# A change to a kernel

A Trainium2 kernel in raw Bass. Each change is traced through the code before it is run; then its result is given, and at the end why.

## The inputs

From the reference program:

~~~python
kernel_name = 'mk_dlrm_tower_d1_rec_r8_31a26a'
~~~

The reference program's inputs, by name, type and shape:

~~~text
r_dense: float32 [2048, 128]
ids: int32 [2048, 26]
tbl_0: float32 [12500, 128]
tbl_1: float32 [12500, 128]
tbl_2: float32 [1000, 128]
tbl_3: float32 [1250, 128]
tbl_4: float32 [12500, 128]
tbl_5: float32 [12500, 128]
tbl_6: float32 [1000, 128]
tbl_7: float32 [1000, 128]
tbl_8: float32 [1250, 128]
tbl_9: float32 [12500, 128]
tbl_10: float32 [1000, 128]
tbl_11: float32 [125000, 128]
tbl_12: float32 [12500, 128]
tbl_13: float32 [12500, 128]
tbl_14: float32 [1250, 128]
tbl_15: float32 [12500, 128]
tbl_16: float32 [1000, 128]
tbl_17: float32 [12500, 128]
tbl_18: float32 [1250, 128]
tbl_19: float32 [1000, 128]
tbl_20: float32 [1000, 128]
tbl_21: float32 [1000, 128]
tbl_22: float32 [1000, 128]
tbl_23: float32 [1000, 128]
tbl_24: float32 [1000, 128]
tbl_25: float32 [1000, 128]
W_top1: float32 [479, 512]
b_top1: float32 [512]
W_top2: float32 [512, 256]
b_top2: float32 [256]
W_top3: float32 [256, 1]
~~~

## The kernel

This version passes the check below. Lines that stand in the diff are not repeated here, as marked.

~~~python
from contextlib import ExitStack
import concourse.bass as bass
from concourse import mybir
F32 = mybir.dt.float32
F32R = mybir.dt.float32r
F16 = mybir.dt.float16
I32 = mybir.dt.int32
U32 = mybir.dt.uint32
ALU = mybir.AluOpType
# ... lines 10 to 15 stand in the diff
def plan(table_rows):
    nt = len(table_rows)
    least = min(table_rows)
    small = [f for f in range(nt) if table_rows[f] == least]
    onehot = sorted(small[-(ONEHOT - 1):] + small[:1])
    runs = []
    for n in range(nt + 1):
        if n - 1 in onehot:
            continue
        if runs and runs[-1][-1] == n - 1 and len(runs[-1]) < MAX_ROUND:
            runs[-1].append(n)
        else:
            runs.append([n])
    return onehot, runs
def pair_weight_pieces(nv, half, per_chunk):
    def triu(n, m):
        return n * nv - n * (n + 1) // 2 + m - n - 1
    pieces = []
    for m in range(nv - 1):
        pieces.append((triu(m, m + 1), min(half, nv - 1 - m), m // per_chunk, m % per_chunk * half, 1))
    for n in range(half):
        m = nv - half + n
        while m < nv:
            cnt = min(nv - m, per_chunk - m % per_chunk)
            pieces.append((triu(n, m), cnt, m // per_chunk, m % per_chunk * half + n + nv - m - 1, half - 1))
            m += cnt
    return pieces
def dlrm_tower(nc, r_dense, ids, tables, W1, b1, W2, b2, W3, out):
    B, NT = ids.shape
    D = r_dense.shape[1]
    F1, F2 = W1.shape[1], W2.shape[1]
    NV = NT + 1
    HALF = (NV - 1) // 2
    PAIRS = NV * HALF
    TILES = B // P
    UNITS = TILES // 2
    Q = 2 * P
    NJ, NI = 4, P // 4
    HI = NI // 2
    F1C, F2C = F1 // P, F2 // P
    PC = -(-PAIRS // P)
    MC = NV // PC
    KP = MC * HALF
    WIDE = NV + HALF
    onehot, rounds = plan([t.shape[0] for t in tables])
    NR = len(rounds)
    flat = [n for r in rounds for n in r]
    place = {n: i for i, n in enumerate(flat)}
    V = tables[onehot[0]].shape[0]
    CH = 8
    VP = V // CH
    assert VP * CH == V and VP <= P and V <= 2048 and D == P and UNITS % 2 == 0 and NR % 2 == 1
    assert NV % 2 == 1 and MC * PC == NV and KP <= P and HI * NV <= 512
    w1_pieces = pair_weight_pieces(NV, HALF, MC)
    SHUFFLED = 16 * NJ * PC
# ... lines 71 to 76 stand in the diff
            return ctx.enter_context(nc.sbuf_tensor(name, shape, dt))
        def psum(name, shape, dt):
            return ctx.enter_context(nc.psum_tensor(name, shape, dt))
        def sem(name):
            return ctx.enter_context(nc.semaphore(name))
        T = sb("T", [P, 2, Q, NV], F32)
        tab_hi = sb("tab_hi", [P, ONEHOT, CH, D], F32R)
        tab_lo = sb("tab_lo", [P, ONEHOT, CH, D], F32R)
        hot = sb("hot", [P, 2, CH, Q], F32R)
        rows = sb("rows", [P, 2, len(flat), D], F32)
        gram = sb("gram", [P, NV, Q // NJ], F32)
        pairs = sb("pairs", [P, 2, PC, Q], F32)
        w1 = sb("w1", [P, PC + 1, F1], F32)
        w2 = sb("w2", [P, F1C, F2], F32)
        w3 = sb("w3", [P, F2C], F32)
        bias1 = sb("bias1", [P, F1C], F32)
        bias2 = sb("bias2", [P, F2C], F32)
        h1 = sb("h1", [P, F1C, Q], F32)
        h2 = sb("h2", [P, F2C, 2, P], F32)
# ... lines 96 to 119 stand in the diff
        shuffled = [sem(f"shuffled{i}") for i in range(2)]
        dots_last_stored = [sem(f"dots_last_stored{l}") for l in range(2)]
        shuffled_last = [sem(f"shuffled_last{l}") for l in range(2)]
        stored = sem("stored")
# ... lines 124 to 140 stand in the diff
        look_free = sem("look_free")
        gram_done = sem("gram_done")
        gram_free = sem("gram_free")
        l1_done = sem("l1_done")
        h1_ready = sem("h1_ready")
        l2_done = sem("l2_done")
        h2_ready = sem("h2_ready")
        l3_done = sem("l3_done")
        y_ready = sem("y_ready")
        ids_v = ids.rearrange("(p t) f -> p t f", p=P)
        dense_v = r_dense.rearrange("(p t) d -> p t d", p=P)
        T_tile = [[T[:, par].rearrange("p (j l i) n -> p l n j i", j=NJ, l=2)[:, l] for l in range(2)]
                  for par in range(2)]
        QJ = Q // NJ
        def tile_of(it, a, l):
            return 4 * it + 2 * a + l
        def ids_bank(u):
            banks = [mlp_ps[:, 0].rearrange("p f q -> p (f q)"), mlp_ps[:, 1].rearrange("p f q -> p (f q)"),
                     look_ps[:, 0], look_ps[:, 1]]
            return banks[u // 2][:, u % 2 * Q:(u % 2 + 1) * Q]
        turns = [[("turn", l, r) for r in range(NR)] for l in range(2)]
        looks = [("look", k) for k in range(ONEHOT)]
        EARLY = ONEHOT // 2
        START = looks[:EARLY] + turns[0] + looks[EARLY:]
        SECOND = [turns[1][0], looks[NR], turns[1][1], turns[1][2], *looks[NR + 1:ONEHOT - 1], *turns[1][3:],
                  looks[ONEHOT - 1]]
# ... lines 167 to 186 stand in the diff
        @block.sync
        def _(sp):
            def load_idx(it, a, l):
                t, s = tile_of(it, a, l), (2 * a + l) % 4
                sp.dma_start(idx[:, s, :], ids_v[:, bass.ds(t, 1), :].rearrange("p a f -> p (a f)")
                             ).then_inc(idx_landed[s], 16)
            def load_dense(it, a, l):
                t = tile_of(it, a, l)
                sp.dma_start(rows[:, l, place[0], :], dense_v[:, bass.ds(t, 1), :].rearrange("p a d -> p (a d)")
                             ).then_inc(dense_landed[l], 16)
            def load_raw(k):
                if k >= RAWS:
                    sp.wait_ge(lo_ready, k - RAWS + 1)
                sp.dma_start(raw[k % RAWS], tables[onehot[k]].rearrange("(p c) d -> p (c d)", c=CH)
                             ).then_inc(raw_landed[k % RAWS], 16)
            def load_weights():
                for w_row, cnt, c, r, step in w1_pieces:
                    sp.dma_start(w1[r:r + step * (cnt - 1) + 1:step, c, :], W1[w_row:w_row + cnt, :]
                                 ).then_inc(weights_landed, 16)
                sp.dma_start(w1[:, PC, :], W1[PAIRS:PAIRS + D, :]).then_inc(weights_landed, 16)
                sp.dma_start(w2[:], W2.rearrange("(c p) f -> p c f", p=P)).then_inc(weights_landed, 16)
                with nc.allow_non_contiguous_dma(reason="a few hundred words"):
# ... lines 209 to 215 stand in the diff
                    if not last:
                        sp.wait_ge(turned, 2 * NR + NR * (tile_of(it, a, l) + 1))
                        load_dense(it, a + 1, l)
                        if l == 0:
                            load_idx(it, a + 1, 1)
                    if l == 0 and weights:
                        load_weights()
                if last:
                    for l in range(2):
                        shuffle_last(l)
                    return
                sp.wait_ge(gram_free, 2 + 4 * (2 * it + a + 1))
                rows_v = dots[a % 2].rearrange("j (m n i) -> (j m) n i", m=NI, n=WIDE)
                sp.dma_start(rows_v[:, 0:NV, :], gram[:]).then_inc(dots_stored, 16)
                sp.dma_start(rows_v[:, NV:WIDE, :], gram[:, 0:HALF]).then_inc(dots_stored, 16)
                sp.wait_ge(dots_stored, 32 * (2 * it + a + 1))
                for c in range(PC):
                    first, step = MC * c * WIDE + MC * c + 1, WIDE + 1
                    for j in range(NJ):
                        src = dots[a % 2, j, first * QJ:(first + MC * step) * QJ].rearrange("(m x) -> m x", m=MC)
                        sp.dma_start(pairs[0:KP, a % 2, c, j * QJ:(j + 1) * QJ],
                                     src[:, 0:HALF * QJ].rearrange("m (k i) -> m k i", i=QJ)
                                     ).then_inc(shuffled[a % 2], 16)
            def shuffle_last(l):
                sp.wait_ge(gram_free, 2 + 2 * (TILES - 1 + l))
                dst = dots_last[l, 0:NV].rearrange("m n (j i) -> j m n i", j=NJ)
                for j in range(NJ):
                    sp.dma_start(dst[j], gram_last[l][32 * j:32 * j + NV]).then_inc(dots_last_stored[l], 16)
                sp.wait_ge(dots_last_stored[l], 16 * NJ)
                flat_dots = dots_last[l].rearrange("m n s -> (m n s)")
                for c in range(PC):
                    first, step = MC * c * WIDE + MC * c + 1, WIDE + 1
                    src = flat_dots[first * P:(first + MC * step) * P].rearrange("(m x) -> m x", m=MC)
                    sp.dma_start(pairs[0:KP, 1, c, l * P:(l + 1) * P],
                                 src[:, 0:HALF * P].rearrange("m (k s) -> m k s", s=P)
# ... lines 251 to 268 stand in the diff
        @block.gpsimd
        def _(pool):
            nc.gpsimd.memset(ident[:], 0.0).then_inc(ident_zero, 1)
            pool.wait_ge(ident_zero, 1)
            nc.gpsimd.affine_select(out=ident[:], in_=ident[:], compare_op=ALU.not_equal, fill=1.0, base=0,
# ... lines 274 to 282 stand in the diff
                pool.wait_ge(turned, NR * (t + 1))
                pool.sem_inc(tiles_begun, 1)
                for r in range(NR):
                    for n in rounds[r]:
                        if n == 0:
                            continue
                        pool.indirect_dma_start(
                            rows[:, l, place[n], :], None, tables[n - 1],
                            bass.IndirectOffsetOnAxis(ap=idx[:, s, n - 1:n].bitcast(U32), axis=0),
                        ).then_inc(rows_landed[l][r], 16)
            with pool.Fori(0, UNITS // 2) as it:
                for a in range(2):
                    for l in range(2):
# ... lines 296 to 310 stand in the diff
                    dve.wait_ge(hi_ready, k - 1)
                nc.vector.tensor_scalar(top[k % 2].bitcast(I32), raw[k % RAWS].bitcast(I32), -(1 << LOW_BITS), None,
                                        ALU.bitwise_and).then_inc(top_ready, 1)
# ... lines 314 to 326 stand in the diff
                for h in range(2):
                    dve.wait_ge(gram_done, 2 * tile_of(it, a, l) + h + 1)
                    i0 = l * NI + h * HI
                    nc.vector.tensor_copy(
                        gram[:, :, i0:i0 + HI],
                        gram_ps[:, h, 0:HI * NV].rearrange("p (i n) -> p n i", n=NV)).then_inc(gram_free, 1)
            def gram_last_out(l):
                for h in range(2):
                    dve.wait_ge(gram_done, 2 * (TILES - 2 + l) + h + 1)
                    dots_v = gram_ps[:, h, 0:HI * NV].rearrange("p (i n) -> p n i", n=NV)
# ... lines 337 to 389 stand in the diff
                act.wait_ge(l1_done, 2 * (2 * it + a) + half + 1)
                for f in range(half * F1C // 2, (half + 1) * F1C // 2):
                    nc.scalar.activation(h1[:, f], mlp_ps[:, half, f % 2], ACT.Relu, bias=bias1[:, f:f + 1]
                                         ).then_inc(h1_ready, 1)
            def h2_out(it, a):
                act.wait_ge(l2_done, 2 * it + a + 1)
                for f in range(F2C):
                    nc.scalar.activation(h2[:, f].rearrange("p l (j i) -> p j l i", j=NJ),
                                         mlp_ps[:, 0, f].rearrange("p (j l i) -> p j l i", j=NJ, l=2),
                                         ACT.Relu, bias=bias2[:, f:f + 1]
                                         ).then_inc(h2_ready, 1)
            def y_out(it, a):
                act.wait_ge(l3_done, 2 * it + a + 1)
                nc.scalar.copy(y[:, bass.ds(tile_of(it, a, 0), 2)], mlp_ps[:, 1, 0, 0:2]).then_inc(y_ready, 1)
            def unit(it, a, order, layer1=True, layer2=True):
                for r in range(NR):
                    if order is ORDER:
                        turn_out(it, a, 0, r, r + 1, order)
                        if layer2 and r == NR - 2:
# ... lines 409 to 433 stand in the diff
                unit(it, 0, ORDER)
                unit(it, 1, ORDER)
            end = UNITS // 2 - 1
            unit(end, 0, ORDER)
            turn_out(end, 1, 0, 0, NR - 1, LAST)
            h2_out(end, -1)
# ... lines 440 to 452 stand in the diff
                    for f in range(half * F1C // 2, (half + 1) * F1C // 2):
                        nc.scalar.activation(h1[:, f, l * P:(l + 1) * P], last_l1(l, f), ACT.Relu,
                                             bias=bias1[:, f:f + 1]).then_inc(h1_ready, 1)
                act.wait_ge(l2_done, UNITS + l)
                for f in range(F2C):
                    nc.scalar.activation(h2[:, f, l], last_l2(l, f), ACT.Relu, bias=bias2[:, f:f + 1]
                                         ).then_inc(h2_ready, 1)
                act.wait_ge(l3_done, UNITS + l)
                nc.scalar.copy(y[:, TILES - 2 + l:TILES - 1 + l], last_l3(l)).then_inc(y_ready, 1)
# ... lines 462 to 486 stand in the diff
                use = 2 * it + a + 1
                for r in range(first_round, end_round):
                    if 0 in rounds[r]:
# ... lines 490 to 502 stand in the diff
                        for j in range(NJ):
                            q = (j * 2 + l) * NI + h * HI + i
                            mm = pe.matmul(gram_ps[32 * j:32 * j + NV, h, i * NV:(i + 1) * NV],
                                           T[:, a % 2, q, :], T[:, a % 2, q, 0:NV], start=True, stop=True)
                    mm.then_inc(gram_done, 1)
            def layer1(it, a, first, end):
                for i in range(first, end):
                    f, c = i // (PC + 1), i % (PC + 1)
                    if i == 0:
                        pe.wait_ge(weights_landed, WEIGHTS)
                        pe.wait_ge(shuffled[a % 2], SHUFFLED * (it + a // 2 + 1))
                    kk = P if c == PC else KP
                    rhs = T[:, a % 2, :, 0] if c == PC else pairs[:kk, a % 2, c]
                    mm = pe.matmul(mlp_ps[:, f * 2 // F1C, f % 2], w1[:kk, c, f * P:(f + 1) * P], rhs,
                                   start=(c == 0), stop=(c == PC))
                    if c == PC and f % 2 == 1:
                        mm.then_inc(l1_done, 1)
            def layer2(it, a, first, end):
                for i in range(first, end):
                    f, c = i // F1C, i % F1C
                    if i == 0:
                        pe.wait_ge(h1_ready, F1C * (2 * it + a + 1))
                    mm = pe.matmul(mlp_ps[:, 0, f], w2[:, c, f * P:(f + 1) * P], h1[:, c],
                                   start=(c == 0), stop=(c == F1C - 1))
                    if i == F2C * F1C - 1:
                        mm.then_inc(l2_done, 1)
            def layer3(it, a):
                pe.wait_ge(h2_ready, F2C * (2 * it + a + 1))
                for l in range(2):
                    for c in range(F2C):
                        mm = pe.matmul(mlp_ps[:, 1, 0, l:l + 1], h2[:, c, l], w3[:, c:c + 1],
                                       start=(c == 0), stop=(c == F2C - 1))
                mm.then_inc(l3_done, 1)
            def unit(it, a, order, mlp1=True, mlp2=True):
                def look(k):
                    lookup(it, a + 1, k, order, (it, a))
                for r in range(NR):
                    if order is ORDER:
                        turn(it, a, 0, r, r + 1, order)
                        if mlp2 and r < NR - 1:
                            layer2(it, a - 2, L2_CUT[r], L2_CUT[r + 1])
                        if mlp2 and r == NR - 1:
                            layer3(it, a - 2)
                        look(r)
                if order is ORDER:
                    products(it, a, 0, turns[0][-1], order)
                else:
                    products(it, a, 0, START[-1], START)
                    for r in range(NR):
                        look(r)
                for r in range(NR):
                    turn(it, a, 1, r, r + 1, order)
                    if mlp1:
                        layer1(it, a - 1, L1_CUT[r], L1_CUT[r + 1])
                    if r == 0:
                        look(NR)
                    if r == 2:
                        for k in range(NR + 1, ONEHOT - 1):
                            look(k)
                products(it, a, 1, turns[1][-1], order)
                look(ONEHOT - 1)
            L2_CUT = [r * F2C * F1C // (NR - 1) for r in range(NR)]
            L1_CUT = [r * F1C * (PC + 1) // NR for r in range(NR + 1)]
            pe.wait_ge(ident_ready, 1)
            pe.wait_ge(ids_hot_ready, 3)
            for t in range(TILES):
                mm = pe.transpose(ids_bank(t // 2)[:, (t % 2) * P:(t % 2 + 1) * P],
# ... lines 570 to 579 stand in the diff
                lookup(0, 0, k, START, (0, 0))
            unit(0, 0, FIRST, mlp1=False, mlp2=False)
            unit(0, 1, ORDER, mlp2=False)
            with pe.Fori(1, UNITS // 2 - 1) as it:
                unit(it, 0, ORDER)
                unit(it, 1, ORDER)
            end = UNITS // 2 - 1
            unit(end, 0, ORDER)
            for r in range(NR - 1):
                turn(end, 1, 0, r, r + 1, LAST)
                layer2(end, -1, L2_CUT[r], L2_CUT[r + 1])
            turn(end, 1, 0, NR - 1, NR, LAST)
# ... lines 592 to 606 stand in the diff
                dense = T[:, 1].rearrange("p (j l i) n -> p l j i n", j=NJ, l=2)[:, l, :, :, 0]
                for f in range(F1C):
                    for c in range(PC + 1):
                        kk = P if c == PC else KP
                        mm = pe.matmul(last_l1(l, f), w1[:kk, c, f * P:(f + 1) * P],
                                       dense if c == PC else pairs[:kk, 1, c, l * P:(l + 1) * P],
                                       start=(c == 0), stop=(c == PC))
                    if f % 2 == 1:
                        mm.then_inc(l1_done, 1)
                for f in range(F2C):
                    for c in range(F1C):
                        if f == 0:
                            pe.wait_ge(h1_ready, F1C * (UNITS - 1 + l) + c + 1)
                        mm = pe.matmul(last_l2(l, f), w2[:, c, f * P:(f + 1) * P], h1[:, c, l * P:(l + 1) * P],
                                       start=(c == 0), stop=(c == F1C - 1))
                mm.then_inc(l2_done, 1)
                pe.wait_ge(h2_ready, F2C * (UNITS + l))
                for c in range(F2C):
                    mm = pe.matmul(last_l3(l), h2[:, c, l], w3[:, c:c + 1], start=(c == 0), stop=(c == F2C - 1))
                mm.then_inc(l3_done, 1)
_INS = ['r_dense', 'ids'] + [f'tbl_{i}' for i in range(26)] + ['W_top1', 'b_top1', 'W_top2', 'b_top2', 'W_top3']
def kernel(**inputs):
    import numpy as _np
    import concourse.bacc as _bacc
    from concourse import mybir as _mybir
    from concourse.bass_utils import run_bass_kernel_spmd as _run
    nc = _bacc.Bacc("TRN2", target_bir_lowering=False, num_devices=1)
    arrays, args = {}, []
    for name in _INS:
        a = _np.ascontiguousarray(inputs[name])
        arrays[f"in_{name}_dram"] = a
        args.append(nc.dram_tensor(f"in_{name}_dram", a.shape, _mybir.dt.from_np(a.dtype), kind="ExternalInput").ap())
    out = nc.dram_tensor("out_0_dram", (inputs['r_dense'].shape[0], 1), _mybir.dt.float32, kind="ExternalOutput").ap()
    dlrm_tower(nc, args[0], args[1], args[2:28], *args[28:33], out)
    r = _run(nc, [arrays], core_ids=[0])
    return r.results[0]["out_0_dram"]
~~~

## The check

Each version is built for the chip and then run in the instruction-level simulator with its race detector on. The run must end, and the outputs must be finite and agree with the reference within bounds. A version can fail by a data race, a semaphore race, a deadlock, NaN or inf, wrong values, a read of memory that it has not written, or a refusal by the build. The simulator fills memory that was never written with NaN and refuses most reads of bytes that still belong to an earlier tile.

## Change 1, to the kernel above

~~~diff
--- before.py
+++ after.py
@@ -10,6 +10,7 @@
 ACT = mybir.ActivationFunctionType
 P = 128
 ONEHOT = 8
+RING = 4
 RAWS = 4
 MAX_ROUND = 4
 LOW_BITS = 12
@@ -71,6 +72,7 @@
     SHUFFLED_LAST = 16 * PC
     WEIGHTS = 16 * (len(w1_pieces) + 5)
     dots = nc.dram_tensor("dots", (2, NJ, NI * WIDE * Q // NJ), F32, kind="Internal").ap()
+    ids_rows = nc.dram_tensor("ids_rows", (UNITS, ONEHOT, Q), F16, kind="Internal").ap()
     dots_last = nc.dram_tensor("dots_last", (2, NV + 1, WIDE, P), F32, kind="Internal").ap()
     with ExitStack() as ctx:
         def sb(name, shape, dt):
@@ -96,24 +98,26 @@
         y = sb("y", [P, TILES], F32)
         ids_all = sb("ids_all", [P, TILES, NT], I32)
         ids_hot = sb("ids_hot", [P, ONEHOT * (TILES - 1) + P], F32)
-        ids_t = sb("ids_t", [P, UNITS + 1, Q], F16)
+        ids_near = sb("ids_near", [P, 2, ONEHOT, Q], F16)
         idx = sb("idx", [P, 4, NT], I32)
         ident = sb("ident", [P, P], F32)
         row_no = sb("row_no", [P, CH], F32)
-        pick = sb("pick", [P, ONEHOT, P], F16)
         stage = T[:, 1].rearrange("p q n -> p (q n)")
         raw = [stage[:VP, i * CH * D:(i + 1) * CH * D] for i in range(RAWS)]
         top = [stage[:VP, (RAWS + i) * CH * D:(RAWS + i + 1) * CH * D] for i in range(2)]
+        ids_t = pairs[:].rearrange("p a c q -> p (a c q)").bitcast(F16)[0:ONEHOT, 0:UNITS * Q].rearrange(
+            "p (u q) -> p u q", u=UNITS)
         gram_last = [rows[:, l].rearrange("p n d -> p (n d)")[:, 0:WIDE * NI].rearrange(
             "p (n i) -> p n i", n=WIDE) for l in range(2)]
-        look_ps = psum("look_ps", [P, 2, 512], F32)
-        ids_ps = psum("ids_ps", [P, 2, 512], F32)
+        look_ps = psum("look_ps", [P, RING, 512], F32)
         gram_ps = psum("gram_ps", [P, 2, 512], F32)
         mlp_ps = psum("mlp_ps", [P, 2, 2, Q], F32)
         idx_landed = [sem(f"idx_landed{i}") for i in range(4)]
         dense_landed = [sem(f"dense_landed{i}") for i in range(2)]
         rows_landed = [[sem(f"rows_landed{i}_{r}") for r in range(NR)] for i in range(2)]
         ids_landed = sem("ids_landed")
+        ids_rows_stored = sem("ids_rows_stored")
+        ids_near_landed = [sem(f"ids_near_landed{i}") for i in range(2)]
         raw_landed = [sem(f"raw_landed{i}") for i in range(RAWS)]
         weights_landed = sem("weights_landed")
         dots_stored = sem("dots_stored")
@@ -124,17 +128,13 @@
         tiles_begun = sem("tiles_begun")
         ident_zero = sem("ident_zero")
         ident_ready = sem("ident_ready")
-        pick_zero = sem("pick_zero")
-        pick_ready = sem("pick_ready")
         row_no_ready = sem("row_no_ready")
         ids_hot_ready = sem("ids_hot_ready")
-        ids_t_zero = sem("ids_t_zero")
         ids_turned = sem("ids_turned")
         ids_t_ready = sem("ids_t_ready")
         top_ready = sem("top_ready")
         hi_ready = sem("hi_ready")
         lo_ready = sem("lo_ready")
-        ids_spread = sem("ids_spread")
         hot_ready = sem("hot_ready")
         hot_looked = sem("hot_looked")
         turned = sem("turned")
@@ -167,20 +167,20 @@
         FIRST = looks[:NR] + SECOND
         ORDER = [key for r in range(NR) for key in (turns[0][r], looks[r])] + SECOND
         LAST = turns[0] + turns[1]
-        assert len(START) + len(FIRST) == ONEHOT + len(ORDER) and len(ORDER) % 2 == 0 and ONEHOT % 2 == 0
+        assert len(START) + len(FIRST) == ONEHOT + len(ORDER) and 2 * len(ORDER) % RING == 0 and ONEHOT % 2 == 0
         def use_of(it, a, key, order):
             if order is START:
                 return START.index(key)
             if order is FIRST:
                 return len(START) + FIRST.index(key)
             return ONEHOT + len(ORDER) * (2 * it + a) + order.index(key)
-        def bank_of(key, order):
-            return use_of(0, 0, key, order) % 2
+        def bank_of(a, key, order):
+            return use_of(0, a, key, order) % RING
         def last_l1(l, f):
             bank = (mlp_ps[:, f // 2].rearrange("p f q -> p (f q)") if l == 0 else look_ps[:, f // 2])
             return bank[:, f % 2 * P:(f % 2 + 1) * P]
         def last_l2(l, f):
-            return ids_ps[:, l, f * P:(f + 1) * P]
+            return look_ps[:, 2 + l, f * P:(f + 1) * P]
         def last_l3(l):
             return last_l1(l, 0)[:, 0:1]
         block = ctx.enter_context(nc.Block())
@@ -209,7 +209,13 @@
                     sp.dma_start(w3[:], W3.rearrange("(c p) o -> p (c o)", p=P)).then_inc(weights_landed, 16)
                     sp.dma_start(bias1[:], b1.rearrange("(c p) -> p c", p=P)).then_inc(weights_landed, 16)
                     sp.dma_start(bias2[:], b2.rearrange("(c p) -> p c", p=P)).then_inc(weights_landed, 16)
-            def unit(it, a, last=False, weights=False):
+            def load_ids_near(it, a):
+                sp.dma_start(ids_near[:, a % 2], ids_rows[bass.ds(2 * it + a, 1)].rearrange("u k q -> u (k q)")
+                             .to_broadcast([P, ONEHOT * Q])).then_inc(ids_near_landed[a % 2], 16)
+            def unit(it, a, last=False, weights=False, ids_ahead=True):
+                if ids_ahead:
+                    sp.wait_ge(hot_ready, ONEHOT * (2 * it + a + 1))
+                    load_ids_near(it, a + 2)
                 if not last:
                     load_idx(it, a + 1, 0)
                 for l in range(2):
@@ -251,18 +257,25 @@
                                  ).then_inc(shuffled_last[l], 16)
             load_idx(0, 0, 0)
             sp.dma_start(ids_all[:], ids_v).then_inc(ids_landed, 16)
-            load_raw(0)
-            load_raw(1)
+            for k in range(RAWS):
+                load_raw(k)
             load_idx(0, 0, 1)
+            sp.wait_ge(ids_t_ready, UNITS)
+            sp.dma_start(ids_rows.rearrange("u k q -> k u q"), ids_t).then_inc(ids_rows_stored, 16)
             load_dense(0, 0, 0)
             load_dense(0, 0, 1)
-            for k in range(2, ONEHOT):
+            sp.wait_ge(ids_rows_stored, 16)
+            load_ids_near(0, 0)
+            load_ids_near(0, 1)
+            for k in range(RAWS, ONEHOT):
                 load_raw(k)
             unit(0, 0, weights=True)
-            with sp.Fori(0, UNITS // 2 - 1) as it:
+            unit(0, 1)
+            with sp.Fori(1, UNITS // 2 - 1) as it:
+                unit(it, 0)
                 unit(it, 1)
-                unit(it, 2)
-            unit(UNITS // 2 - 1, 1, last=True)
+            unit(UNITS // 2 - 1, 0, ids_ahead=False)
+            unit(UNITS // 2 - 1, 1, last=True, ids_ahead=False)
             sp.wait_ge(y_ready, UNITS + 1)
             sp.dma_start(out.rearrange("(p t) o -> p (t o)", p=P), y[:]).then_inc(stored, 16)
             sp.wait_ge(stored, 16)
@@ -274,9 +287,6 @@
                                     pattern=[[-1, P]], channel_multiplier=1).then_inc(ident_ready, 1)
             nc.gpsimd.iota(row_no[:], pattern=[[1, CH]], base=0, channel_multiplier=CH,
                            allow_small_or_imprecise_dtypes=True).then_inc(row_no_ready, 1)
-            pool.wait_ge(pick_zero, 1)
-            nc.gpsimd.affine_select(out=pick[:], in_=pick[:], compare_op=ALU.not_equal, fill=1.0, base=0,
-                                    pattern=[[-1, ONEHOT], [0, P]], channel_multiplier=1).then_inc(pick_ready, 1)
             def gather(it, a, l):
                 t, s = tile_of(it, a, l), (2 * a + l) % 4
                 pool.wait_ge(idx_landed[s], 16 * (it + (2 * a + l) // 4 + 1))
@@ -296,15 +306,13 @@
                         gather(it, a, l)
         @block.vector
         def _(dve):
-            nc.vector.memset(pick[:], 0.0).then_inc(pick_zero, 1)
-            for h in range(2):
-                nc.vector.memset(gram_ps[:, h, :], 0.0).then_inc(gram_free, 1)
-            nc.vector.memset(ids_t[:], 0.0).then_inc(ids_t_zero, 1)
             nc.vector.memset(ids_hot[:, ONEHOT * TILES:], 0.0).then_inc(ids_hot_ready, 1)
             dve.wait_ge(ids_landed, 16)
             ids_hot_v = ids_hot[:, 0:ONEHOT * TILES].rearrange("p (t k) -> p t k", k=ONEHOT)
             nc.vector.tensor_copy(ids_hot_v[:, :, 0:1], ids_all[:, :, onehot[0]:onehot[0] + 1]).then_inc(ids_hot_ready, 1)
             nc.vector.tensor_copy(ids_hot_v[:, :, 1:], ids_all[:, :, onehot[1]:onehot[-1] + 1]).then_inc(ids_hot_ready, 1)
+            for h in range(2):
+                nc.vector.memset(gram_ps[:, h, :], 0.0).then_inc(gram_free, 1)
             def split(k):
                 dve.wait_ge(raw_landed[k % RAWS], 16 * (k // RAWS + 1))
                 if k >= 2:
@@ -314,13 +322,15 @@
                 dve.wait_ge(top_ready, k + 1)
                 nc.vector.tensor_tensor(tab_lo[:VP, k].rearrange("p c d -> p (c d)"), raw[k % RAWS], top[k % 2],
                                         ALU.subtract).then_inc(lo_ready, 1)
-            def compare(g, k):
-                dve.wait_ge(ids_spread, g + 1)
+            def compare(it, a, k):
+                g = ONEHOT * (2 * it + a) + k
+                dve.wait_ge(ids_near_landed[a % 2], 16 * (it + a // 2 + 1))
                 if not (isinstance(g, int) and g < 2):
                     dve.wait_ge(hot_looked, g - 1)
-                nc.vector.tensor_tensor(
-                    hot[:VP, k % 2], ids_ps[:VP, k % 2, 0:Q].unsqueeze(1).to_broadcast([VP, CH, Q]),
-                    row_no[:VP, :].unsqueeze(2).to_broadcast([VP, CH, Q]), ALU.is_equal).then_inc(hot_ready, 1)
+                for c in range(CH):
+                    eq = nc.vector.tensor_scalar(hot[:VP, k % 2, c], ids_near[:VP, a % 2, k], row_no[:VP, c:c + 1],
+                                                 None, ALU.is_equal)
+                eq.then_inc(hot_ready, 1)
             def gram_out(it, a, l):
                 if l == 0 and not (isinstance(it, int) and (it, a) == (0, 0)):
                     dve.wait_ge(dots_stored, 32 * (2 * it + a))
@@ -337,53 +347,55 @@
                     nc.vector.tensor_copy(gram_last[l][:, 0:NV, h * HI:(h + 1) * HI], dots_v)
                     nc.vector.tensor_copy(gram_last[l][:, NV:WIDE, h * HI:(h + 1) * HI], dots_v[:, 0:HALF]
                                           ).then_inc(gram_free, 1)
-            def unit(it, a):
-                g = ONEHOT * (2 * it + a + 1)
+            def unit(it, a, ahead=True):
                 for k in range(2, NR + 2):
-                    compare(g + k, k)
+                    compare(it, a + 1, k)
                 gram_out(it, a, 0)
-                for k in range(NR + 2, ONEHOT + 1):
-                    compare(g + k, k)
+                for k in range(NR + 2, ONEHOT):
+                    compare(it, a + 1, k)
+                if ahead:
+                    compare(it, a + 2, 0)
                 gram_out(it, a, 1)
-                compare(g + ONEHOT + 1, ONEHOT + 1)
-            split(0)
-            split(1)
+                if ahead:
+                    compare(it, a + 2, 1)
+            for k in range(RAWS):
+                split(k)
             dve.wait_ge(row_no_ready, 1)
-            compare(0, 0)
-            compare(1, 1)
-            for k in range(2, ONEHOT):
-                split(k)
-                compare(k, k)
-            compare(ONEHOT, 0)
-            compare(ONEHOT + 1, 1)
+            for k in range(ONEHOT):
+                if k + RAWS < ONEHOT:
+                    split(k + RAWS)
+                compare(0, 0, k)
+            compare(0, 1, 0)
+            compare(0, 1, 1)
             unit(0, 0)
-            with dve.Fori(0, UNITS // 2 - 1) as it:
+            unit(0, 1)
+            with dve.Fori(1, UNITS // 2 - 1) as it:
+                unit(it, 0)
                 unit(it, 1)
-                unit(it, 2)
+            unit(UNITS // 2 - 1, 0, ahead=False)
             for l in range(2):
                 gram_last_out(l)
         @block.scalar
         def _(act):
-            nc.scalar.nop().then_inc(look_free, 2)
-            act.wait_ge(ids_t_zero, 1)
-            ids_t_v = ids_t[:].rearrange("p u (j l i) -> p u l j i", j=NJ, l=2)
+            nc.scalar.nop().then_inc(look_free, RING)
+            ids_t_v = ids_t.rearrange("p u (j l i) -> p u l j i", j=NJ, l=2)
             for u in range(UNITS):
                 act.wait_ge(ids_turned, u // 2 + 1)
-                nc.scalar.copy(ids_t_v[0:ONEHOT, u], ids_bank(u)[0:ONEHOT].rearrange("p (l j i) -> p l j i", l=2, j=NJ)
+                nc.scalar.copy(ids_t_v[:, u], ids_bank(u)[0:ONEHOT].rearrange("p (l j i) -> p l j i", l=2, j=NJ)
                                ).then_inc(ids_t_ready, 1)
             def hi_out(k):
                 act.wait_ge(top_ready, k + 1)
                 nc.scalar.copy(tab_hi[:VP, k].rearrange("p c d -> p (c d)"), top[k % 2]).then_inc(hi_ready, 1)
-            def hot_out(it, a, k, order):
+            def hot_out(it, a, k, order, user=0):
                 act.wait_ge(hot_looked, ONEHOT * (2 * it + a) + k + 1)
-                nc.scalar.copy(T[:, a % 2, :, onehot[k] + 1], look_ps[:, bank_of(("look", k), order), 0:Q]
+                nc.scalar.copy(T[:, a % 2, :, onehot[k] + 1], look_ps[:, bank_of(user, ("look", k), order), 0:Q]
                                ).then_inc(look_free, 1)
             def turn_out(it, a, l, first_round, end_round, order):
                 for r in range(first_round, end_round):
                     n, cnt = rounds[r][0], len(rounds[r])
                     act.wait_ge(turned, 2 * NR + NR * tile_of(it, a, l) + r + 1)
                     nc.scalar.copy(T_tile[a % 2][l][:, n:n + cnt],
-                                   look_ps[:, bank_of(("turn", l, r), order), 0:cnt * P].rearrange(
+                                   look_ps[:, bank_of(a, ("turn", l, r), order), 0:cnt * P].rearrange(
                                        "p (n j i) -> p n j i", n=cnt, j=NJ)).then_inc(look_free, 1)
             def h1_out(it, a, half):
                 act.wait_ge(weights_landed, WEIGHTS)
@@ -409,25 +421,26 @@
                             h2_out(it, a - 2)
                         if layer2 and r == NR - 1:
                             y_out(it, a - 2)
-                    hot_out(it, a + 1, r, order)
+                    hot_out(it, a + 1, r, order, a)
                 turn_out(it, a, 1, 0, 1, order)
-                hot_out(it, a + 1, NR, order)
+                hot_out(it, a + 1, NR, order, a)
                 turn_out(it, a, 1, 1, 3, order)
                 if layer1:
                     h1_out(it, a - 1, 0)
                 for k in range(NR + 1, ONEHOT - 1):
-                    hot_out(it, a + 1, k, order)
+                    hot_out(it, a + 1, k, order, a)
                 turn_out(it, a, 1, 3, NR, order)
                 if layer1:
                     h1_out(it, a - 1, 1)
-                hot_out(it, a + 1, ONEHOT - 1, order)
+                hot_out(it, a + 1, ONEHOT - 1, order, a)
+            for k in range(RAWS):
+                hi_out(k)
             for k in range(ONEHOT):
-                hi_out(k)
-                if k >= 1:
-                    hot_out(0, 0, k - 1, START)
+                if k + RAWS < ONEHOT:
+                    hi_out(k + RAWS)
                 if k == EARLY:
                     turn_out(0, 0, 0, 0, NR, START)
-            hot_out(0, 0, ONEHOT - 1, START)
+                hot_out(0, 0, k, START)
             unit(0, 0, FIRST, layer1=False, layer2=False)
             unit(0, 1, ORDER, layer2=False)
             with act.Fori(1, UNITS // 2 - 1) as it:
@@ -440,13 +453,10 @@
             turn_out(end, 1, 0, NR - 1, NR, LAST)
             y_out(end, -1)
             h1_out(end, 0, 0)
-            turn_out(end, 1, 1, 0, 1, LAST)
             h1_out(end, 0, 1)
-            turn_out(end, 1, 1, 1, 3, LAST)
+            turn_out(end, 1, 1, 0, NR, LAST)
             h2_out(end, 0)
-            turn_out(end, 1, 1, 3, 4, LAST)
             y_out(end, 0)
-            turn_out(end, 1, 1, 4, NR, LAST)
             for l in range(2):
                 for half in range(2):
                     act.wait_ge(l1_done, 2 * (UNITS - 1) + 2 * l + half + 1)
@@ -462,25 +472,15 @@
         @block.tensor
         def _(pe):
             nc.tensor.nop().then_inc(turned, 2 * NR)
-            def spread(it, a, k):
-                pe.matmul(ids_ps[:, k % 2, 0:Q], pick[:, k], ids_t[:, unit_no(it, a)], start=True, stop=True
-                          ).then_inc(ids_spread, 1)
-            def unit_no(it, a):
-                return 2 * it + a
             def lookup(it, a, k, order, users):
-                g = ONEHOT * (2 * it + a) + k
-                pe.wait_ge(hot_ready, g + 1)
-                if k + 2 < ONEHOT:
-                    spread(it, a, k + 2)
-                else:
-                    spread(it, a + 1, k + 2 - ONEHOT)
+                pe.wait_ge(hot_ready, ONEHOT * (2 * it + a) + k + 1)
                 if order is START:
                     pe.wait_ge(hi_ready, k + 1)
                     pe.wait_ge(lo_ready, k + 1)
                 pe.wait_ge(look_free, use_of(*users, ("look", k), order) + 1)
                 for c in range(CH):
                     for half, w in enumerate((tab_hi, tab_lo)):
-                        mm = pe.matmul(look_ps[:, bank_of(("look", k), order), 0:Q], w[:VP, k, c], hot[:VP, k % 2, c],
+                        mm = pe.matmul(look_ps[:, bank_of(users[1], ("look", k), order), 0:Q], w[:VP, k, c], hot[:VP, k % 2, c],
                                        start=(c == 0 and half == 0), stop=(c == CH - 1 and half == 1))
                 mm.then_inc(hot_looked, 1)
             def turn(it, a, l, first_round, end_round, order):
@@ -490,13 +490,13 @@
                         pe.wait_ge(dense_landed[l], 16 * use)
                     pe.wait_ge(rows_landed[l][r], 16 * (len(rounds[r]) - (0 in rounds[r])) * use)
                     pe.wait_ge(look_free, use_of(it, a, ("turn", l, r), order) + 1)
-                    bank = bank_of(("turn", l, r), order)
+                    bank = bank_of(a, ("turn", l, r), order)
                     for i, n in enumerate(rounds[r]):
                         mm = pe.transpose(look_ps[:, bank, i * P:(i + 1) * P], rows[:, l, place[n], :], ident[:])
                     mm.then_inc(turned, 1)
             def products(it, a, l, last_use, order):
                 t = tile_of(it, a, l)
-                pe.wait_ge(look_free, 2 + use_of(it, a, last_use, order) + 1)
+                pe.wait_ge(look_free, RING + use_of(it, a, last_use, order) + 1)
                 for h in range(2):
                     pe.wait_ge(gram_free, 2 * t + h + 1)
                     for i in range(HI):
@@ -570,10 +570,7 @@
                                   ids_hot[:, t * ONEHOT:t * ONEHOT + P], ident[:])
                 if t % 4 == 3:
                     mm.then_inc(ids_turned, 1)
-            pe.wait_ge(pick_ready, 1)
             pe.wait_ge(ids_t_ready, UNITS)
-            spread(0, 0, 0)
-            spread(0, 0, 1)
             for k in range(ONEHOT):
                 if k == EARLY:
                     turn(0, 0, 0, 0, NR, START)
@@ -592,15 +589,13 @@
             layer3(end, -1)
             products(end, 1, 0, turns[0][-1], LAST)
             layer1(end, 0, 0, F1C * (PC + 1) // 2)
-            turn(end, 1, 1, 0, 1, LAST)
             pe.wait_ge(y_ready, UNITS - 2)
             layer1(end, 0, F1C * (PC + 1) // 2, F1C * (PC + 1))
-            turn(end, 1, 1, 1, 3, LAST)
-            layer2(end, 0, 0, F2C * F1C)
-            turn(end, 1, 1, 3, 4, LAST)
+            turn(end, 1, 1, 0, NR, LAST)
+            layer2(end, 0, 0, F1C)
+            products(end, 1, 1, turns[1][-1], LAST)
+            layer2(end, 0, F1C, F2C * F1C)
             layer3(end, 0)
-            turn(end, 1, 1, 4, NR, LAST)
-            products(end, 1, 1, turns[1][-1], LAST)
             for l in range(2):
                 pe.wait_ge(shuffled_last[l], SHUFFLED_LAST)
                 pe.wait_ge(y_ready, UNITS - 1)
~~~

### Trace

1. Hunks in order.
 - `RING = 4`.
 - DRAM `ids_rows` (UNITS, 8, 256) F16.
 - SBUF `ids_near` replaces `ids_t` and `pick`, and `ids_t` becomes an F16 view of `pairs`.
 - `look_ps` grows to 4 banks and `ids_ps` goes.
 - Semaphores `ids_rows_stored` and `ids_near_landed[2]` are added; four are removed.
 - `bank_of` takes a unit parity, and `last_l2` moves to `look_ps[:, 2 + l]`.
 - sync: `load_ids_near`, new `unit` flags, new start order.
 - gpsimd: `pick` fill removed.
 - vector: memsets moved or removed, `compare` becomes 8 `tensor_scalar`, new loops.
 - scalar: RING nop, `hi_out` order, tail order.
 - tensor: `spread` removed, RING in `products`, tail order.

2. Sizes. NT=26 gives NV=27, HALF=13, PC=3, MC=9, KP=117, WIDE=40. Eight one-hot vectors leave 19 in `flat`; the tail's old `(4, NR)` fits NR=5. `ids_bank` has four banks of two units, so UNITS is at most 8; take 8, TILES=16. `last_l1` over two banks gives F1C=4, and F2C=2.

3. Does space hold? PSUM: look 4, gram 2, mlp 2 = 8 banks. SBUF: `ids_near` is 2\*8\*256\*2 = 8192 bytes, against 9\*256\*2 + 8\*128\*2 = 6656 removed, so +1536. The large total: T 55296, tables 65536, hot 16384, rows 19456, gram 6912, pairs 6144, w1 8192, w2 4096, h1 4096, h2 2048, small ones about 3700, `ids_near` 8192: about 200064. The Trainium skill's SBUF page leaves about 208 KiB (212992) usable, so it fits by over 12 KiB.

4. `ids_t` in `pairs`: a partition of `pairs` has 1536 words = 3072 halves, and 8\*256 = 2048 are used on partitions 0..7. The scalar engine writes all 8 units; sync waits `ids_t_ready, UNITS` before the store. Could a shuffle overwrite it too early? Shuffles are issued by sync after `sp.wait_ge(ids_rows_stored, 16)`. That same wait orders the DRAM read of `ids_rows`. The store's shapes are both [8, 8, 256].

5. `load_ids_near`: source [1, 2048] broadcast to [128, 2048], destination [128, 8, 256]. Are differing shapes legal? The passing shuffle moves `[m k i]` of [9,13,64] into [117,64], so equal counts are taken. A repeated source is allowed for a DMA. The dynamic `bass.ds(2 * it + a, 1)` has the form already used for `ids_v`.

6. Semaphore values of `ids_near_landed`. Unit u waits 16\*(u//2+1): `compare(0,2,0)` waits 32, `compare(0,3,0)` waits 32 on slot 1. The load for unit u+2 waits `hot_ready >= 8*(u+1)`, which follows the last read of unit u's ids and therefore the arrival of the slot's previous load. One load per semaphore is in flight. The last load is `unit(2, 1)`: 2\*2+3 = 7, in bounds.

7. `compare`: eight `tensor_scalar` on [VP, 256], F16 input, [VP,1] F32 scalar, F32R output, SBUF, all starting at partition 0. `row_no[p, c] = 8p + c` matches the table view `(p c) d`. Ids below 2048 are exact in F16. Only the last op increments; is `hot` complete? VectorE is strict FIFO and the increment sits on the last writer. The buffer's WAR is `hot_looked, g - 1`, before the first of the eight. `row_no_ready` is awaited before all compares.

8. Ring. START has 13 uses, FIRST 13, ORDER 18; 26 = 8+18, and 36 % 4 = 0. Use u waits `look_free >= u+1` with 4 initial: evacuation u-4 done. Bank for unit (it, a): (8+18\*(2it+a)+i) % 4 = (8+18a+i) % 4. `hot_out(it, a + 1, r, order, a)` and `users[1]` both pass the user's parity. LAST at unit 7: (8+126+i) % 4 equals (26+i) % 4. `products` waits 4+use+1, so every evacuation through the named use is finished.

9. Does scalar evacuate in use order at the start? Looks 0..3, at k=4 `turn_out(0, 0, 0, 0, NR, START)`, then hot 4..7: this equals START. Tensor has the turns before lookup 4. The first uses of banks 0 and 1 overlap `ids_bank`; `pe.wait_ge(ids_t_ready, UNITS)` closes it.

10. Start deadlock?
 - Vector copies ids before any split, tensor turns them, scalar copies them before `hi_out(0)`, so sync's `ids_t_ready` wait is met.
 - Splits 0..3 need only raws 0..3; split(2) needs `hi_ready` 1 and split(3) needs 2, supplied by the first scalar loop.
 - k=0: split(4) needs raw 4 (`lo_ready` 1, sync past the near loads) and `hi_ready` 3. Scalar's `hi_out(4)` then gets `top_ready` 5 before hot_out(0).
 - k=3: split(7) needs `hi_ready` 6, which is hi_out(5), ahead of hot_out(1), whose lookup is supplied. No cycle.
 Raw and top lie in `T[:, 1]`; the first write of that half by `hot_out` needs `hot_looked` 9, after lookup 7 waited `lo_ready` and `hi_ready` 8.

11. Middle. Sync `unit(0,0)` waits `hot_ready` 8, needing lookup 5 of unit 0, whose gathers and dense rows were requested already. Vector `unit(0,0)`: compares g=10..14 wait `hot_looked` 9..13, supplied after `products(0,0,0)`; gram_out; g=15 waits 14; g=16 waits 15 and near slot 0 at 32, requested at sync's unit(0,0) head. The gram_out of l=1 follows, which sync needs for `gram_free` 6. g=17 waits 16, look(7), which needs `hot_ready` 16, already given. In unit u, vector's `dots_stored` 32u needs sync to finish unit u-1, whose `gram_free` inputs are complete. The loop it=1,2 repeats this.

12. Vector's end: unit(2,1) compares 0,1 of unit 7; `unit(3, 0, ahead=False)` does 2..7. Total 64 lookups, 64 compares, none extra. Moving the `gram_ps` memsets leaves them before the products through `gram_free` 1 and 2.

13. Removed waits: `pick_*`, `ids_t_zero` and `ids_spread` guarded only buffers now gone. `ids_t` no longer needs zeros because only its 8 written partitions are read.

14. Tail.
 - Tensor: layer1 halves, then all turns l=1, layer2 f=0, products, layer2 f=1, layer3. Scalar: `h1_out` both, turn_out 0..4, `h2_out`, `y_out`. Turn 4 (use 9) needs evacuation of use 5, available once both h1 parts are out; their `l1_done` precedes the turns. No circular wait.
 - `y_ready` 6 is unit 5's `y_out`, ahead of `h1_out`. Layer2 is split between complete groups, so the start bit for f=1 harms nothing.
 - `gram_last[1]` overlays `rows[:, 1]`: written after `gram_done` of products, after the turns.
 - `last_l2` banks 2 and 3 and `last_l1(1)` banks 0 and 1 are evacuated by the products wait. During l=1 scalar may still read mlp while tensor writes look banks 0 and 1: disjoint.
 - Final `y_ready` = 7+2 = 9 = UNITS+1.

15. Do rows, T or pairs lean on the old ring depth? T rewrites follow `turned` or `hot_looked` values that come after earlier products in tensor order. `pairs[a%2]` for unit u is written after unit u's `gram_free`, beyond layer1 of u-2. `rows` reloads wait on `turned`.

16. Weighing: no fault is found. The riskiest new access is the broadcast reload of `ids_near`, closed by `sp.wait_ge(hot_ready, ONEHOT * (2 * it + a + 1))`; next is `ids_t` inside `pairs`, closed by the `ids_rows_stored` wait. Residual doubt lies in the builder's handling of the widening bitcast and the DRAM broadcast. The forecast is a pass.

Verdict before the run: it passes the check (chance of passing: 88 in 100).

### Result

The version passed the check.

## Why change 1 passed

A near version deadlocked:

~~~text
DeadlockException: Deadlock detected!
simulate(): machine quiescent with 27 timeline(s) still parked — deadlock:
  core 0 I-1323: parked on SemWait { wait: SyncWait { sync_type: semaphore, id: 144, ant_name: Some("hot_looked"), wait_mode: sem_ge_imm, wait_value: Some(1), wait_reg: None }, receive_overhead_ns: 8 }
  core 0 I-1792: parked on SemWait { wait: SyncWait { sync_type: semaphore, id: 143, ant_name: Some("hot_ready"), wait_mode: sem_ge_imm, wait_value: Some(1), wait_reg: None }, receive_overhead_ns: 12 }
[cut]
~~~

From that version to this one:

~~~diff
--- before.py
+++ after.py
@@ -434,11 +434,12 @@
                     h1_out(it, a - 1, 1)
                 hot_out(it, a + 1, ONEHOT - 1, order, a)
+            for k in range(RAWS):
+                hi_out(k)
             for k in range(ONEHOT):
-                hi_out(k)
-                if k >= 1:
-                    hot_out(0, 0, k - 1, START)
+                if k + RAWS < ONEHOT:
+                    hi_out(k + RAWS)
                 if k == EARLY:
                     turn_out(0, 0, 0, 0, NR, START)
-            hot_out(0, 0, ONEHOT - 1, START)
+                hot_out(0, 0, k, START)
             unit(0, 0, FIRST, layer1=False, layer2=False)
             unit(0, 1, ORDER, layer2=False)
~~~

The place most easily broken is the start-up exchange between vector and scalar over the two `top` buffers. `split(k)` waits `dve.wait_ge(hi_ready, k - 1)`, and vector now runs `split(k + RAWS)` before `compare(0, 0, k)`. So `split(4)` needs `hi_ready` 3 before the first compare.

In the near version scalar ran `hi_out(0)`, `hi_out(1)`, then `hot_out(0, 0, 0, START)`, leaving `hi_ready` at 2. That `hot_out` waits `hot_looked` 1, which needs lookup 0. Lookup 0 waits `hot_ready` 1, which needs the compare behind `split(4)`. The message shows parked waits on `hot_looked` 1 and `hot_ready` 1. They are likely scalar's and tensor's; vector's park on `hi_ready` 3 is not in the printed part.

Here `for k in range(RAWS): hi_out(k)` comes first, so `hi_ready` reaches 4 with no lookup. `split(4)` and `split(5)` need 3 and 4, and `split(6)` needs 5 from `hi_out(4)`, ahead of `hot_out(0)`. `split(7)` needs 6 from `hi_out(5)`, behind `hot_out(0)` only, and compare 0 has already been issued. The deciding rule comes from the code: each in-order stream must make every increment before a wait that depends on it.

The trace in hindsight. Step 10 decided it: it traced `split(4)` at `hi_ready` 3 and `split(7)` at 6 against scalar's new order, the same exchange that stopped the near version. Recounted: 13, 13 and 18 uses, 36 % 4 = 0, `y_ready` 7 + 2 = 9, and a space sum of about 200,050 bytes. Step 2 chose UNITS = 8 from a printed upper bound, and its widths F1 and F2 are inferred from shapes. Step 5 rested the copy's legality on equal element counts. The pass settles the doubts about the bitcast view and the DRAM broadcast for the build and simulator; a chip run is not run.

To carry over. When a producer's loop is made to run several items ahead over a small buffer ring, check that the consumer frees those slots before its first wait on the producer's later output, counting each semaphore for the first and last items run ahead.
